# Transformer with binarised attention weights, layer norms and gated expert feed-forward blocks

A Trainium2 kernel in raw Bass, and a series of changes to it. Each change is traced through the code, then its result is given.

The kernel runs two rounds of layer norm, attention, a second layer norm with gate logits, a threshold search and an eight-expert feed-forward block, with the activations held in `xs`. Each engine has its own instruction stream, and hand-placed semaphores order the streams. A layer norm handles eight blocks of 512 columns: the scalar and vector engines normalise into `xn`, the tensor engine transposes into two alternating PSUM banks, the scalar engine writes the float16 high part `xh`, and the vector engine writes the remainder `xl`. Attention goes through steps of eight rows whose work items rotate over PSUM banks 0, 1 and 5. The second layer norm is spread over the last step by `closing`, with a tail for block 7, and its logits collect in PSUM bank 5 until the vector engine copies them to `lg`.

## The inputs

The reference program's inputs, by name, type and shape:

~~~text
L0_attn_a_x: float32 [16, 256, 128]
L0_attn_a_Wq: float32 [128, 128]
L0_attn_a_bq: float32 [128]
L0_attn_a_Wk: float32 [128, 128]
L0_attn_a_bk: float32 [128]
L0_attn_a_Wv: float32 [128, 128]
L0_attn_a_bv: float32 [128]
L0_attn_a_Wp: float32 [128, 128]
L0_attn_a_bp: float32 [128]
L0_attn_b_Wq: float32 [128, 128]
L0_attn_b_bq: float32 [128]
L0_attn_b_Wk: float32 [128, 128]
L0_attn_b_bk: float32 [128]
L0_attn_b_Wv: float32 [128, 128]
L0_attn_b_bv: float32 [128]
L0_attn_b_Wo: float32 [128, 128]
L0_attn_b_bo: float32 [128]
L0_attn_b_rel_emb: float32 [257, 8]
L0_ffn_gate_weight: float32 [8, 128]
L0_ffn_w1: float32 [8, 512, 128]
L0_ffn_b1: float32 [8, 512]
L0_ffn_w2: float32 [8, 128, 512]
L0_ffn_b2: float32 [8, 128]
~~~

## The kernel

This version passes the check below. Parts that the changes do not touch are left out, as marked.

~~~python
from contextlib import ExitStack
import concourse.bass as bass
from concourse import mybir
F32 = mybir.dt.float32
F16 = mybir.dt.float16
I32 = mybir.dt.int32
ALU = mybir.AluOpType
ACT = mybir.ActivationFunctionType
AX = mybir.AxisListType
P = 128
B, T, D = 16, 256, 128
NT = B * T
TILES = NT // P
HEADS, DH = 16, 8
G = 4
SLOTS = HEADS // G
KH = T // P
NB = 2
PAIRS = B // NB
GT = NB * T
QH = T // 2
QCOLS = NB * HEADS * QH
EXPERTS, HID = 8, 512
HC = HID // P
BLOCKS = NT // 512
GATED = 4 * 128 * 6
EPS = 1e-5
REL = 2 * T - 1
REL_MAX = 128
MROW = 24
MSCALE = 256.0
SCALE = float(DH) ** -0.5
ONE = 2
BLK = 10
# ... lines 35 to 93 left out
    def __init__(self, sem):
        self.cnt = sem("cnt")
        self.tot = sem("tot")
        self.step = sem("step")
        self.gate = sem("gate")
# ... lines 99 to 115 left out
def network(nc, x, wa, wb, bias_a, bias_b, bv_a, bv_b, bp_a, bp_b, rel, masks, ident, gate, w1, b1, w2, b2, out):
    with ExitStack() as ctx:
        def sb(name, shape, dt):
            return ctx.enter_context(nc.sbuf_tensor(name, shape, dt))
# ... lines 120 to 185 left out
        ps = ctx.enter_context(nc.psum_tensor("ps", [P, 8, 512], F32))
        def region(u):
            return ps[:, 2 + u % 3, :]
        def sem(phase):
            return lambda name: ctx.enter_context(nc.semaphore(f"{phase}_{name}"))
        su = Setup(sem("setup"))
        LN = [LayerNorm(sem(f"ln{n}")) for n in range(4)]
        AT = [Attention(sem(f"attn{n}")) for n in "ab"]
        TH = [Threshold(sem(f"thr{n}")) for n in range(2)]
        FF = [Experts(sem(f"ffn{n}")) for n in range(2)]
        out_done = ctx.enter_context(nc.semaphore("out_done"))
        block = ctx.enter_context(nc.Block())
        def heads(cols, b, slot):
            return cols.rearrange("p (g b s q) -> p g b s q", g=G, b=NB, s=SLOTS)[:, :, b, slot, :]
        def since(eng, sem, n):
            if not isinstance(n, int) or n > 0:
                eng.wait_ge(sem, n)
        @block.sync
        def _(sp):
# ... lines 205 to 214 left out
            for a in range(2):
                s = AT[a]
                if a == 0:
                    for dst, src in ((raw1, w1), (raw2, w2)):
                        sp.dma_start(dst, src).then_inc(FF[0].raw, 16)
                with sp.Fori(0, PAIRS // 2) as i:
                    for k in range(4):
# ... lines 222 to 224 left out
                if a == 1:
                    sp.wait_ge(s.s2, 32 * PAIRS)
                    for dst, src in ((raw1, w1), (raw2, w2)):
                        sp.dma_start(dst, src).then_inc(FF[1].raw, 16)
            sp.wait_ge(FF[1].gated, ONE + BLOCKS * EXPERTS)
            for n in range(4):
                sp.dma_start(out[:, 1024 * n:1024 * n + 1024], xs[:, 1024 * n:1024 * n + 1024]).then_inc(out_done, 16)
            sp.wait_ge(out_done, 64)
        QUERIES = range(4)
        KEYS_VALUES = range(4, 10)
        def beside(p, qh, projections, rel_on):
            t, pn = 2 * p + qh + 1, p + 1 + qh
            return [("relative", k, t) for k in range(16)] * rel_on + [("first", k, t) for k in range(16)] \
                + [("project", k, pn) for k in projections[:2]] + [("maxima", 0, t)] \
                + [("project", k, pn) for k in projections[2:]]
        def before(rel_on):
            return [("project", k, 0) for k in range(10)] + beside(0, -1, [], rel_on) + [("project", k, 1) for k in QUERIES]
        def portion(v, part, items, projections):
            early, late = len(projections[:2]), len(projections[2:])
            n = len(items) - early - late - 1
            if v < 6:
                c = 2 * v + part
                return range(n * c // 12, n * (c + 1) // 12 + (early + 1 if c == 11 else 0))
            n += early + 1
            return range(n + late * (v - 6) // 2, n + late * (v - 5) // 2) if part else []
        def bank(n):
            return ps[:, (0, 1, 5)[n % 3], :]
        def opening(work, count, first, rest):
            first(0)
            first(1)
            for n in (0, 1):
                rest(n)
                first(n + 2)
            for n in range(count):
                work(n)
                if 4 <= n < 10:
                    rest(n - 2)
                    if n < 8:
                        first(n)
        def closing(v, first, rest):
            if v == 0:
                first(0)
                first(1)
            else:
                rest(v - 1)
                if v < 6:
                    first(v + 1)
        def pe_setup(pe):
            pe.wait_ge(su.consts, 176)
            pe.wait_ge(su.weights, 48)
            for k in range(2 * BLK):
                raw = rawa if k < BLK else rawb
                if k == 0:
                    pe.wait_ge(su.binar, 1)
                if k >= 2:
                    pe.wait_ge(su.evac, k - 1)
                kk = k % BLK
                nc.tensor.transpose(ps[:, k % 2, 0:P], raw[:, kk * P:kk * P + P], ident32[:]).then_inc(su.tr, 1)
        def pe_ln(pe, s, after):
            banks = (0, 1) if after else (6, 7)
            def transposes(n):
                j = n % 2
                pe.wait_ge(s.normed, n + 1)
                pe.wait_ge(s.normed2, n + 1)
                since(pe, s.low, n - 1)
                for t in range(4):
                    m = nc.tensor.transpose(ps[:, banks[j], t * P:t * P + P], xn[after][:, j, t * P:t * P + P],
                                            ident32[:])
                m.then_inc(s.tr, 1)
            def logits(n):
                if not after:
                    return
                pe.wait_ge(s.low, n + 1)
                for t in range(4):
                    k = n * 4 + t
                    o = ps[:, 5, k * EXPERTS:(k + 1) * EXPERTS]
                    nc.tensor.matmul(o, xh[:, k * P:k * P + P], gth[:], start=True, stop=False)
                    nc.tensor.matmul(o, xh[:, k * P:k * P + P], gtl[:], start=False, stop=False)
                    m = nc.tensor.matmul(o, xl[:, k * P:k * P + P], gth[:], start=False, stop=True)
                m.then_inc(s.logit, 1)
            return transposes, logits
        def pe_attn(pe, a):
# ... lines 307 to 319 left out
            def prep(o, k, p):
                if k < 8:
# ... lines 322 to 324 left out
                    nc.tensor.matmul(o, wth[a][:, w], xl[:, tok], start=False, stop=False)
                    nc.tensor.matmul(o, wtl[a][:, w], xh[:, tok], start=False, stop=True).then_inc(s.proj, 1)
                else:
                    for j in range(2):
# ... lines 329 to 335 left out
            def relative(o, u, p, par, qh):
                kh, qc = u // 8, u % 8
                if u == 0:
                    pe.wait_ge(s.qm, 8 * p + 4 * qh + 4)
                cols = qm[par][:, qh * QCOLS:(qh + 1) * QCOLS]
                for j in range(16):
# ... lines 342 to 357 left out
            def first_pass(o, w, p, par, qh):
                b, slot, kh = w // 8, w // 2 % 4, w % 2
                if w == 0:
                    pe.wait_ge(s.split, 8 * (p + 1))
                    pe.wait_ge(s.qm, 8 * p + 4 * qh + 4)
                    if rel_on:
                        pe.wait_ge(s.e_high, 16 * (2 * p + qh + 1))
                scores(o, b, slot, kh, par, qh, False).then_inc(s.s1, 1)
            def max_transpose(o, t):
                pe.wait_ge(s.r2, t + 1)
                nc.tensor.transpose(o[:, 0:P], r2[:], ident32[:]).then_inc(s.rt, 1)
            def work(items, n, p, par, qh):
                if n >= 3:
                    left(*items[n - 3])
                kind, k, x = items[n]
                if kind == "project":
                    prep(bank(n), k, x)
                elif kind == "relative":
                    relative(bank(n), k, p, par, qh)
                elif kind == "first":
                    first_pass(bank(n), k, p, par, qh)
                else:
                    max_transpose(bank(n), x)
            def second_pass(v, t, par, qh):
# ... lines 382 to 386 left out
                for kh in range(KH):
# ... lines 388 to 390 left out
                    elif u >= 3:
                        pe.wait_ge(s.exp, 16 * t + u - 2)
                    scores(region(u), b, slot, kh, par, qh, True).then_inc(s.s2, 1)
            def pv(v, t, p, par):
                b, slot = v // 4, v % 4
# ... lines 396 to 406 left out
            def out_transpose(n):
                pe.wait_ge(s.o_copy, n + 1)
                since(pe, s.x_new, n)
                for slot in range(SLOTS):
                    m = nc.tensor.transpose(ps[:, 7, slot * QH:slot * QH + QH], osb[:, slot * QH:slot * QH + QH],
                                            ident32[:])
                m.then_inc(s.ot, 1)
            def back_transpose(n):
                pe.wait_ge(s.a, n + 1)
                nc.tensor.transpose(ps[:, 7, 0:P], asb[:], ident32[:]).then_inc(s.at, 1)
            def project(n):
                pe.wait_ge(s.at_copy, n + 1)
                nc.tensor.matmul(ps[:, 7, 0:P], ats[:], wpt[a][:], start=True, stop=True).then_inc(s.pp, 1)
            def step(p, par, qh, projections, first=False, last=False):
                t = 2 * p + qh
                pn, parn, qn = (p, par, 1) if qh == 0 else (p + 1, 1 - par, 0)
                items = beside(p, qh, projections, rel_on)
                for v in range(8):
                    second_pass(v, t, par, qh)
                    if v == 0 and not last:
                        if qh == 0:
                            pe.wait_ge(s.evac, 8 * PAIRS if isinstance(p, int) and p == PAIRS - 1 else 8 * p + 12)
                        else:
                            pe.wait_ge(s.v_out, 4 * (p + 2))
                    for part in range(2):
                        if part == 0 and not first:
                            if v == 0:
                                pv(7, t - 1, p if qh else p - 1, par if qh else 1 - par)
                            if v == 1:
                                out_transpose(2 * t - 1)
                            if v == 2:
                                back_transpose(2 * t - 1)
                            if v == 3:
                                project(2 * t - 1)
                        if part == 0 and v == 5:
                            out_transpose(2 * t)
                        if part == 1 and v:
                            pv(v - 1, t, p, par)
                        if part == 1 and v == 6:
                            back_transpose(2 * t)
                        if part == 1 and v == 7:
                            project(2 * t)
                        for n in portion(v, part, items, projections) if not last else []:
                            work(items, n, pn, parn, qn)
                    if last:
                        closing(v, *next_ln)
            items = before(rel_on)
            def begin(n):
                if n == 0:
                    pe.wait_ge(LN[2 * a].low, 1)
                if items[n] == ("project", 0, 1):
                    pe.wait_ge(LN[2 * a].low, 8)
                work(items, n, 0, 0, 0)
            next_ln = pe_ln(pe, LN[2 * a + 1], 1)
            opening(begin, len(items), *pe_ln(pe, LN[2 * a], 0))
            step(0, 0, 0, KEYS_VALUES, first=True)
            with pe.Fori(0, PAIRS // 2 - 1) as i:
                for par in range(2):
                    step(2 * i + par, par, 1, QUERIES)
                    step(2 * i + par + 1, 1 - par, 0, KEYS_VALUES)
            step(PAIRS - 2, 0, 1, [])
            step(PAIRS - 1, 1, 0, [])
            step(PAIRS - 1, 1, 1, [], last=True)
            t = 2 * PAIRS - 1
            pv(7, t, PAIRS - 1, 1)
            out_transpose(2 * t + 1)
            back_transpose(2 * t + 1)
            project(2 * t + 1)
            for stage in next_ln:
                stage(7)
        def pe_threshold(pe, s):
            pe.wait_ge(s.cnt, 1)
            nc.tensor.matmul(ps[:, 6, 0:1], ones16[:], cnt[:, 0:1], start=True, stop=True).then_inc(s.tot, 1)
            with pe.Fori(0, 15) as i:
                pe.wait_ge(s.cnt, 3 * i + 4)
                nc.tensor.matmul(ps[:, 6, 0:3], ones16[:], cnt[:], start=True, stop=True).then_inc(s.tot, 1)
            pe.wait_ge(s.cnt, 47)
            nc.tensor.matmul(ps[:, 6, 0:1], ones16[:], cnt[:, 0:1], start=True, stop=True).then_inc(s.tot, 1)
        def pe_ffn(pe, s, ln):
            def up(i, e):
                for c in range(HC):
                    n = HC * (EXPERTS * i + e) + c
                    since(pe, s.gelu, ONE + n - HC + 1)
                    w = slice(e * HID + c * P, e * HID + c * P + P)
                    tok = bass.ds(i * 512, 512)
                    nc.tensor.matmul(ps[:, c, :], w1h[:, w], xh[:, tok], start=True, stop=False)
                    nc.tensor.matmul(ps[:, c, :], w1h[:, w], xl[:, tok], start=False, stop=False)
                    nc.tensor.matmul(ps[:, c, :], w1l[:, w], xh[:, tok], start=False, stop=True).then_inc(s.mm1, 1)
            def down(i, e):
                n = EXPERTS * i + e
                hi, lo = ((hh, hl), (hh2, hl2))[e % 2]
                pe.wait_ge(s.low, ONE + HC * (n + 1))
                pe.wait_ge(s.high, HC * (n + 1))
                pe.wait_ge(s.gated, ONE + n - 1)
                for t in range(4):
                    for c in range(HC):
                        h = slice(c * 512 + t * P, c * 512 + t * P + P)
                        w = slice((e * HC + c) * P, (e * HC + c + 1) * P)
                        o = ps[:, 4 + e % 2, t * P:t * P + P]
                        nc.tensor.matmul(o, hi[:, h], w2h[:, w], start=c == 0, stop=False)
                        nc.tensor.matmul(o, hi[:, h], w2l[:, w], start=False, stop=False)
                        m = nc.tensor.matmul(o, lo[:, h], w2h[:, w], start=False, stop=c == HC - 1)
                m.then_inc(s.mm2, 1)
            def tokens(i, last):
                for e in range(1, EXPERTS + 1 - last):
                    up(i + e // EXPERTS, e % EXPERTS)
                    if e == 2:
                        pe.wait_ge(s.gst, i + 1)
                        pe.wait_ge(s.b2_used, ONE + i)
                        for t in range(4):
                            m = nc.tensor.transpose(ps[0:EXPERTS, 6, t * P:t * P + P],
# ... lines 518 to 546 left out
        def act_columns(act, s, k, tiles):
            act.wait_ge(s.col, k + 1)
            nc.scalar.activation(lnv[:, 3, tiles], lnv[:, 2, tiles], ACT.Sqrt).then_inc(s.sqrt, 1)
            act.wait_ge(s.cols, k + 1)
        def act_ln(act, s, after):
            banks = (0, 1) if after else (6, 7)
            def normalise(n):
                since(act, s.tr, n - 1)
                for t in range(2, 4):
                    k = n * 4 + t
                    m = nc.scalar.activation(xn[after][:, n % 2, t * P:t * P + P], xs[:, k * P:k * P + P], ACT.Identity,
                                             bias=lnv[:, 3, k:k + 1], scale=lnv[:, 7, k:k + 1])
                m.then_inc(s.normed2, 1)
            def high(n):
                act.wait_ge(s.tr, n + 1)
                nc.scalar.activation(xh[:, n * 512:n * 512 + 512], ps[:, banks[n % 2], :], ACT.Copy).then_inc(s.high, 1)
            return normalise, high
        def act_attn(act, a):
            s = AT[a]
            rel_on = a == 1
            def evacuate(o, k, p):
                act.wait_ge(s.proj, 8 * p + k + 1)
                since(act, s.split, 8 * p + k - 3)
                nc.scalar.activation(x32[:, k % 4, :], o, ACT.Identity, bias=qkb[a][:, k:k + 1])\
                  .then_inc(s.evac, 1)
            def relative_high(o, u, t, qh):
                kh, qc = u // 8, u % 8
                act.wait_ge(s.e, 16 * t + u + 1)
                if u == 0:
                    since(act, s.s2, 16 * (t - 1))
                src = o.rearrange("p (q n) -> p n q", q=16)
                dst = eh[qh][:, kh * QCOLS:(kh + 1) * QCOLS].rearrange("p (n q) -> p n q", q=QH)[
                    :, :, qc * 16:qc * 16 + 16]
                nc.scalar.activation(dst, src, ACT.Copy).then_inc(s.e_high, 1)
            def work(items, n, qh):
                kind, k, x = items[n]
                if kind == "project" and k < 8:
                    evacuate(bank(n), k, x)
                elif kind == "relative":
                    relative_high(bank(n), k, x, qh)
            def exponential(v, t):
                since(act, s.pv, 8 * t + v - 3)
                for kh in range(KH):
                    u = KH * v + kh
                    act.wait_ge(s.s2, 16 * t + u + 1)
                    nc.scalar.activation(pt[:, v % 4, 512 * kh:512 * kh + 512], region(u), ACT.Exp, scale=SCALE)\
                       .then_inc(s.exp, 1)
            def out_copy(n):
                act.wait_ge(s.pv, 4 * (n + 1))
                since(act, s.ot, n)
                nc.scalar.activation(osb[:], ps[:, 6, :], ACT.Copy).then_inc(s.o_copy, 1)
            def back_copy(n):
                act.wait_ge(s.at, n + 1)
                nc.scalar.activation(ats[:], ps[:, 7, 0:P], ACT.Copy).then_inc(s.at_copy, 1)
            def step(p, par, qh, projections, first=False, last=False):
                t = 2 * p + qh
                items = beside(p, qh, projections, rel_on)
                for v in range(8):
                    exponential(v, t)
                    if not first:
                        if v == 0:
                            out_copy(2 * t - 1)
                        if v == 2:
                            back_copy(2 * t - 1)
                    for part in range(2):
                        if part == 1 and v == 4:
                            out_copy(2 * t)
                        if part == 1 and v == 6:
                            back_copy(2 * t)
                        for n in portion(v, part, items, projections) if not last else []:
                            work(items, n, 1 - qh)
                    if last:
                        if v == 0:
                            act_columns(act, LN[2 * a + 1], 0, slice(0, TILES - 4))
                        closing(v, *next_ln)
            items = before(rel_on)
            next_ln = act_ln(act, LN[2 * a + 1], 1)
            act_columns(act, LN[2 * a], 0, slice(0, TILES))
            opening(lambda n: work(items, n, 0), len(items), *act_ln(act, LN[2 * a], 0))
            step(0, 0, 0, KEYS_VALUES, first=True)
            with act.Fori(0, PAIRS // 2 - 1) as i:
                for par in range(2):
                    step(2 * i + par, par, 1, QUERIES)
                    step(2 * i + par + 1, 1 - par, 0, KEYS_VALUES)
            step(PAIRS - 2, 0, 1, [])
            step(PAIRS - 1, 1, 0, [])
            step(PAIRS - 1, 1, 1, [], last=True)
            out_copy(4 * PAIRS - 1)
            back_copy(4 * PAIRS - 1)
            act_columns(act, LN[2 * a + 1], 1, slice(TILES - 4, TILES))
            for stage in next_ln:
                stage(7)
        def act_ffn(act, s):
            def gelu(i, e):
                for c in range(HC):
                    n = HC * (EXPERTS * i + e) + c
                    act.wait_ge(s.mm1, n + 1)
                    since(act, s.low, ONE + n - HC + 1)
                    nc.scalar.activation(h32[:, c * 512:c * 512 + 512], ps[:, c, :], ACT.Gelu_apprx_tanh,
                                         bias=b1s[:, e * HC + c:e * HC + c + 1]).then_inc(s.gelu, 1)
            gelu(0, 0)
            with act.Fori(0, BLOCKS - 1) as i:
                for e in range(1, EXPERTS + 1):
                    gelu(i + e // EXPERTS, e % EXPERTS)
            for e in range(1, EXPERTS):
                gelu(BLOCKS - 1, e)
        @block.scalar
        def _(act):
            act.wait_ge(su.weights, 48)
            act.wait_ge(su.ones, 5)
            nc.scalar.activation(sg, rawa, ACT.Sign).then_inc(su.sign, 1)
            for a in range(2):
                act_attn(act, a)
                act.wait_ge(FF[a].raw, 32)
                act.wait_ge(AT[a].s2, 32 * PAIRS)
                nc.scalar.activation(w1h, raw1, ACT.Copy).then_inc(FF[a].w_high, 1)
                nc.scalar.activation(w2h, raw2, ACT.Copy).then_inc(FF[a].w_high, 1)
                act_ffn(act, FF[a])
        def dve_setup(v):
            nc.vector.memset(vp[0][:], 0.0).then_inc(su.ones, 1)
            nc.vector.memset(vp[1][:], 0.0).then_inc(su.ones, 1)
            nc.vector.memset(ones16[:], 1.0).then_inc(su.ones, 1)
            v.wait_ge(su.ones, 3)
            for n in range(2):
                nc.vector.memset(vp[n][:].rearrange("p (n c) -> p n c", c=32)[:, :, 8:9], 1.0).then_inc(su.ones, 1)
            v.wait_ge(su.x, 64)
            with v.Fori(0, 4) as i:
                for k in range(8):
                    statistics(8 * i + k, LN[0])
            v.wait_ge(su.weights, 48)
            v.wait_ge(su.consts, 176)
            nc.vector.tensor_copy(ident16[:], ident32[:]).then_inc(su.alpha, 1)
            nc.vector.tensor_reduce(alpha[:], rawa.rearrange("p (n c) -> p n c", c=P), AX.X, ALU.add,
                                    apply_absolute_value=True).then_inc(su.alpha, 1)
            v.wait_ge(su.alpha, 2)
            nc.vector.tensor_scalar(alpha[:], alpha[:], 1.0 / D, None, ALU.mult).then_inc(su.alpha, 1)
            v.wait_ge(su.sign, 1)
            v.wait_ge(su.alpha, 3)
            nc.vector.tensor_tensor(sg, sg, rawa, ALU.subtract).then_inc(su.alpha, 1)
            v.wait_ge(su.alpha, 4)
            nc.vector.tensor_tensor(rawa, rawa, sg, ALU.add).then_inc(su.alpha, 1)
            v.wait_ge(su.alpha, 5)
            blocks = rawa.rearrange("p (n c) -> p n c", c=P)
            nc.vector.tensor_tensor(blocks, blocks, alpha[:].unsqueeze(2).broadcast_to([P, BLK, P]), ALU.mult)\
              .then_inc(su.binar, 1)
            for k in range(2 * BLK):
# ... lines 693 to 695 left out
                if kk < 9:
# ... lines 697 to 699 left out
                    nc.vector.tensor_tensor(wtl[a][:, w], src, wth[a][:, w], ALU.subtract).then_inc(su.evac, 1)
                else:
                    nc.vector.tensor_copy(wpt[a][:], src).then_inc(su.evac, 1)
            n = 5 + 18
# ... lines 704 to 712 left out
            nc.vector.scalar_tensor_tensor(out=relh[:], in0=tmp16[:, 0:REL], scalar=mask[:, 1:2], in1=rawr,
                                           op0=ALU.mult, op1=ALU.add).then_inc(su.split, 1)
        def statistics(k, s):
            nc.vector.bn_stats(stats[:, bass.ds(k, 1), :].rearrange("p a b -> p (a b)"), xs[:, bass.ds(k * P, P)])\
              .then_inc(s.stats, 1)
        def dve_columns(v, s, k, tiles):
            v.wait_ge(s.stats, tiles.stop)
            n = [11 * k]
            def link(m):
                n[0] += 1
                m.then_inc(s.rstd, 1)
                v.wait_ge(s.rstd, n[0])
            me, ve, mo, vo = (stats[:, tiles, j] for j in (1, 2, 4, 5))
            c = [lnv[:, j, tiles] for j in range(8)]
            link(nc.vector.tensor_tensor(c[0], me, mo, ALU.add))
            link(nc.vector.tensor_tensor(c[1], me, mo, ALU.subtract))
            link(nc.vector.tensor_tensor(c[4], ve, vo, ALU.add))
            link(nc.vector.tensor_scalar(c[0], c[0], 0.5, None, ALU.mult))
            link(nc.vector.tensor_tensor(c[1], c[1], c[1], ALU.mult))
            link(nc.vector.tensor_scalar(c[4], c[4], 1.0 / D, EPS, ALU.mult, ALU.add))
            nc.vector.scalar_tensor_tensor(out=c[2], in0=c[1], scalar=0.25, in1=c[4], op0=ALU.mult, op1=ALU.add)\
              .then_inc(s.col, 1)
            v.wait_ge(s.sqrt, k + 1)
            link(nc.vector.reciprocal(c[5], c[3]))
            v.wait_ge(s.col, k + 1)
            link(nc.vector.tensor_tensor(c[6], c[5], c[5], ALU.mult))
            link(nc.vector.tensor_tensor(c[6], c[6], c[2], ALU.mult))
            link(nc.vector.tensor_scalar(c[6], c[6], -0.5, 1.5, ALU.mult, ALU.add))
            link(nc.vector.tensor_tensor(c[7], c[6], c[5], ALU.mult))
            nc.vector.scalar_tensor_tensor(out=c[3], in0=c[0], scalar=-1.0, in1=c[7], op0=ALU.mult, op1=ALU.mult)\
              .then_inc(s.cols, 1)
        def dve_ln(v, s, after):
            banks = (0, 1) if after else (6, 7)
            def normalise(n):
                since(v, s.tr, n - 1)
                for t in range(2):
                    k = n * 4 + t
                    m = nc.vector.tensor_scalar(xn[after][:, n % 2, t * P:t * P + P], xs[:, k * P:k * P + P],
                                                lnv[:, 0, k:k + 1], lnv[:, 7, k:k + 1], ALU.subtract, ALU.mult)
                m.then_inc(s.normed, 1)
            def low(n):
                v.wait_ge(s.high, n + 1)
                nc.vector.tensor_tensor(xl[:, n * 512:n * 512 + 512], ps[:, banks[n % 2], :],
                                        xh[:, n * 512:n * 512 + 512], ALU.subtract).then_inc(s.low, 1)
            return normalise, low
        def dve_attn(v, a):
# ... lines 759 to 783 left out
            def relative_low(o, u, t, qh):
                kh, qc = u // 8, u % 8
                v.wait_ge(s.e_high, 16 * t + u + 1)
                src = o.rearrange("p (q n) -> p n q", q=16)
                hi, lo = (e[qh][:, kh * QCOLS:(kh + 1) * QCOLS].rearrange("p (n q) -> p n q", q=QH)[
                    :, :, qc * 16:qc * 16 + 16] for e in (eh, el))
                nc.vector.tensor_tensor(lo, src, hi, ALU.subtract).then_inc(s.e_low, 1)
            def reduce(o, w, t):
# ... lines 792 to 794 left out
                nc.vector.tensor_reduce(dst, o.rearrange("p (g q k) -> p g q k", g=G, k=32), AX.X, ALU.max,
                                        apply_transpose=True).then_inc(s.s1_used, 1)
                if w == 15:
                    v.wait_ge(s.s1_used, 16 * (t + 1))
                    nc.vector.tensor_tensor(r2[:], rmax[:, 0, :], rmax[:, 1, :], ALU.max).then_inc(s.r2, 1)
            def maxima(o, t):
                v.wait_ge(s.rt, t + 1)
                nc.vector.tensor_reduce(m3[:], o[:, 0:P].rearrange("p (k q) -> p q k", k=4), AX.X, ALU.max)\
                  .then_inc(s.m3, 1)
                v.wait_ge(s.m3, t + 1)
                nc.vector.tensor_scalar(m3h[:], m3[:], -1.0 / MSCALE, None, ALU.mult).then_inc(s.m3h, 1)
            def work(items, n, par, qh):
                kind, k, x = items[n]
                if kind == "project":
                    prep(bank(n), k, x, par)
                elif kind == "relative":
                    relative_low(bank(n), k, x, qh)
                elif kind == "first":
                    reduce(bank(n), k, x)
                else:
                    maxima(bank(n), x)
            def normalise(n):
                v.wait_ge(s.ot, n + 1)
                o = ps[:, 7, :].rearrange("p (h c) -> p h c", c=32)
                nc.vector.reciprocal(rden[:].unsqueeze(2), o[:, :, DH:DH + 1]).then_inc(s.rden, 1)
                v.wait_ge(s.rden, n + 1)
                nc.vector.tensor_tensor(asb[:].rearrange("p (h c) -> p h c", c=DH), o[:, :, 0:DH],
                                        rden[:].unsqueeze(2).broadcast_to([P, HEADS, DH]), ALU.mult).then_inc(s.a, 1)
            def residual(n, tile):
                v.wait_ge(s.pp, n + 1)
                xc = xs[:, bass.ds(tile * P, P)]
                nc.vector.tensor_tensor(xc, xc, ps[:, 7, 0:P], ALU.add).then_inc(s.x_new, 1)
            def after(n, tile):
                v.wait_ge(s.x_new, n + 1)
                statistics(tile, LN[2 * a + 1])
            def step(p, par, qh, projections, first=False, last=False):
                t = 2 * p + qh
                items = beside(p, qh, projections, rel_on)
                for c in range(8):
                    if not first:
                        if c == 1:
                            normalise(2 * t - 1)
                        if c == 3:
                            residual(2 * t - 1, 4 * (p if qh else p - 1) + 2 + (1 - qh))
                        if c in (1, 4):
                            after(2 * t - 2 + c // 4, 4 * (p if qh else p - 1) + c // 2 + (1 - qh))
                    if c == 5:
                        normalise(2 * t)
                    for part in range(2):
                        for n in portion(c, part, items, projections) if not last else []:
                            work(items, n, par if qh else 1 - par, 1 - qh)
                    if last:
                        if c == 0:
                            v.wait_ge(s.qm, 8 * PAIRS)
                            dve_columns(v, LN[2 * a + 1], 0, slice(0, TILES - 4))
                        closing(c, *next_ln)
                    if c == 7:
                        residual(2 * t, 4 * p + qh)
            items = before(rel_on)
            next_ln = dve_ln(v, LN[2 * a + 1], 1)
            dve_columns(v, LN[2 * a], 0, slice(0, TILES))
            opening(lambda n: work(items, n, items[n][2], 0), len(items), *dve_ln(v, LN[2 * a], 0))
            v.wait_ge(s.bias, 4)
            step(0, 0, 0, KEYS_VALUES, first=True)
            with v.Fori(0, PAIRS // 2 - 1) as i:
                for par in range(2):
                    step(2 * i + par, par, 1, QUERIES)
                    step(2 * i + par + 1, 1 - par, 0, KEYS_VALUES)
            step(PAIRS - 2, 0, 1, [])
            step(PAIRS - 1, 1, 0, [])
            step(PAIRS - 1, 1, 1, [], last=True)
            normalise(4 * PAIRS - 1)
            residual(4 * PAIRS - 1, 4 * PAIRS - 1)
            after(4 * PAIRS - 2, 4 * PAIRS - 3)
            after(4 * PAIRS - 1, 4 * PAIRS - 1)
            dve_columns(v, LN[2 * a + 1], 1, slice(TILES - 4, TILES))
            for stage in next_ln:
                stage(7)
            v.wait_ge(LN[2 * a + 1].logit, 8)
            nc.vector.tensor_copy(lg[:], ps[:, 5, 0:TILES * EXPERTS]).then_inc(LN[2 * a + 1].logit_out, 1)
        def dve_threshold(v, s):
            n = [0]
            def link(m):
                n[0] += 1
                m.then_inc(s.step, 1)
                v.wait_ge(s.step, n[0])
            neg, sgn, need, kth, reached = (tv[:, k:k + 1] for k in range(5))
            digits = tv[:, 5:8]
# ... lines 883 to 896 left out
            base = n[0]
            with v.Fori(0, 5) as i:
                for r in (3 * i, 3 * i + 1, 3 * i + 2):
                    v.wait_ge(s.step, base + 7 * r)
# ... lines 901 to 926 left out
        def dve_ffn(v, s, ln):
            def split(i, e):
                n = EXPERTS * i + e
                hi, lo = ((hh, hl), (hh2, hl2))[e % 2]
                v.wait_ge(s.mm2, ONE + n - 1)
                for c in range(HC):
                    v.wait_ge(s.high, HC * n + c + 1)
                    w = slice(c * 512, c * 512 + 512)
                    nc.vector.tensor_tensor(lo[:, w], h32[:, w], hi[:, w], ALU.subtract).then_inc(s.low, 1)
            def gated(i, e):
                v.wait_ge(s.mm2, ONE + EXPERTS * i + e + 1)
                v.wait_ge(s.gated, ONE + EXPERTS * i + e)
                if e == 0:
                    v.wait_ge(s.gst, i + 1)
                if e == 3:
                    v.wait_ge(s.b2_used, ONE + i + 1)
                for t in range(4):
                    xc = xs[:, bass.ds(i * 512 + t * P, P)]
# ... lines 945 to 948 left out
                if e == EXPERTS - 1 and ln:
                    v.wait_ge(s.gated, ONE + EXPERTS * (i + 1))
                    for t in range(4):
                        statistics(4 * i + t, ln)
            def tokens(i, last):
                v.wait_ge(s.gated, ONE + EXPERTS * i)
                nc.vector.tensor_copy(gst, lg[:, bass.ds(i * 32, 32)]).then_inc(s.gst, 1)
                for e in range(1, EXPERTS + 1 - last):
# ... lines 957 to 961 left out
                    if e == 3:
                        v.wait_ge(s.b2, i + 1)
                        v.wait_ge(s.gated, ONE + EXPERTS * i + 3)
                        xc = xs[:, bass.ds(i * 512, 512)]
                        nc.vector.tensor_tensor(xc, xc, ps[:, 7, :], ALU.add).then_inc(s.b2_used, 1)
            split(0, 0)
            with v.Fori(0, BLOCKS - 1) as i:
                tokens(i, False)
            tokens(BLOCKS - 1, True)
            gated(BLOCKS - 1, EXPERTS - 1)
        @block.vector
        def _(v):
            dve_setup(v)
            dve_attn(v, 0)
            v.wait_ge(LN[1].logit_out, 1)
            dve_threshold(v, TH[0])
            dve_ffn(v, FF[0], LN[2])
            v.wait_ge(FF[0].gated, ONE + BLOCKS * EXPERTS)
            dve_attn(v, 1)
            v.wait_ge(LN[3].logit_out, 1)
            dve_threshold(v, TH[1])
            dve_ffn(v, FF[1], None)
        @block.gpsimd
        def _(pool):
            nc.gpsimd.memset(zero32[:], 0.0).then_inc(su.ready, 1)
            nc.gpsimd.memset(zero16[:], 0.0).then_inc(su.ready, 1)
            for a in range(2):
                s = AT[a]
                if a:
                    pool.wait_ge(FF[0].mm2, ONE + BLOCKS * EXPERTS)
                nc.gpsimd.memset(share[:], 0.0).then_inc(su.ready, 1)
                pool.wait_ge(su.ready, 3 + a)
                def blocks(p, par):
                    since(pool, s.s2, 32 * (p - 1))
                    pool.wait_ge(s.split, 8 * p + SLOTS)
                    for qh in range(2):
                        for g in range(G):
                            rows = slice(32 * g, 32 * g + 32)
                            o = qh * QCOLS + g * QCOLS // G
                            for b in range(NB):
                                src = qs[rows, :].rearrange("p (s b h q) -> p s b h q", s=SLOTS, b=NB, h=2)[:, :, b, qh, :]
                                dst = qm[par][rows, o + b * SLOTS * QH:o + (b + 1) * SLOTS * QH].rearrange(
                                    "p (s q) -> p s q", s=SLOTS)
                                m = nc.gpsimd.tensor_tensor(
                                    dst, src, zero16[rows, :].unsqueeze(2).broadcast_to([32, SLOTS, QH]), ALU.add)
                            if g == 0:
                                nc.gpsimd.memset(qm[par][rows, o + QCOLS // G:o + QCOLS], 0.0)
                            m.then_inc(s.qm, 1)
                blocks(0, 0)
                pool.wait_ge(LN[2 * a].normed, 8)
                pool.wait_ge(LN[2 * a].normed2, 8)
                pool.wait_ge(s.qm, 8)
                for n in range(4):
                    xc = xs[:, 1024 * n:1024 * n + 1024].rearrange("p (t c) -> p t c", c=P)
                    nc.gpsimd.tensor_tensor(xc, xc, bp[a][:].unsqueeze(1).broadcast_to([P, 8, P]), ALU.add)\
                      .then_inc(s.bias, 1)
                pool.wait_ge(s.bias, 4)
                blocks(1, 1)
                with pool.Fori(1, PAIRS // 2) as i:
                    blocks(2 * i, 0)
                    blocks(2 * i + 1, 1)
                pool.wait_ge(FF[a].w_high, 2)
                nc.gpsimd.tensor_tensor(w1l, raw1, w1h, ALU.subtract).then_inc(FF[a].w_low, 1)
                nc.gpsimd.tensor_tensor(w2l, raw2, w2h, ALU.subtract).then_inc(FF[a].w_low, 1)
                f = FF[a]
                with pool.Fori(0, BLOCKS) as i:
                    for e in range(EXPERTS):
                        n = EXPERTS * i + e
                        hi = (hh, hh2)[e % 2]
                        pool.wait_ge(f.mm2, ONE + n - 1)
                        for c in range(HC):
                            w = slice(c * 512, c * 512 + 512)
                            pool.wait_ge(f.gelu, ONE + HC * n + c + 1)
                            nc.gpsimd.tensor_tensor(hi[:, w], h32[:, w], zero32[:].broadcast_to([P, 512]), ALU.add)\
                              .then_inc(f.high, 1)
def kernel(**inputs):
    import numpy as np
    import concourse.bacc as bacc
    from concourse.bass_utils import run_bass_kernel_spmd as run
    g = {k: np.asarray(v) for k, v in inputs.items()}
    def heads_rows(w):
        n = w.shape[1]
        r = w.reshape(SLOTS, G, DH, n)
        z = np.zeros((SLOTS, G, DH, n), w.dtype)
        return np.concatenate([r, r, r, z], axis=2).reshape(SLOTS, P, n).transpose(1, 0, 2)
    def weights(pre, last):
        q, k, v, p = (g[f"{pre}_W{n}"] for n in ("q", "k", "v", last))
        blocks = [heads_rows(q), heads_rows(k), v[:, None, :], p[:, None, :]]
        return np.ascontiguousarray(np.concatenate(blocks, axis=1).reshape(P, BLK * P))
    def qk_bias(pre):
        q = heads_rows(g[f"{pre}_bq"][:, None])[:, :, 0]
        k = heads_rows(g[f"{pre}_bk"][:, None])[:, :, 0].copy()
        k[MROW, :] = MSCALE
        return np.ascontiguousarray(np.concatenate([q, k], axis=1))
# ... lines 1056 to 1059 left out
    rel = np.tile(np.concatenate([rel, rel, rel, np.zeros_like(rel)], axis=0), (G, 1))
    arrays = {
# ... lines 1062 to 1064 left out
        "bv_a": np.tile(g["L0_attn_a_bv"][None, :], (P, 1)), "bv_b": np.tile(g["L0_attn_b_bv"][None, :], (P, 1)),
        "bp_a": np.tile(g["L0_attn_a_bp"][None, :], (P, 1)), "bp_b": np.tile(g["L0_attn_b_bo"][None, :], (P, 1)),
# ... lines 1067 to 1075 left out
    for name in list(arrays):
        arrays[name] = np.ascontiguousarray(arrays[name])
        args.append(nc.dram_tensor(name, arrays[name].shape, F32, kind="ExternalInput").ap())
    args.append(nc.dram_tensor("out", (P, NT), F32, kind="ExternalOutput").ap())
# ... lines 1080 to 1084 left out
~~~

## The check

Each version is built for the chip and then run in the instruction-level simulator with its race detector on. The run must end, and the outputs must be finite and agree with the reference within bounds. A version can fail by a data race (a PSUM bank conflict among them), a semaphore race, a deadlock, NaN or inf, wrong values, a read of memory that it has not written, or a refusal by the build. The simulator fills memory that was never written with NaN and refuses most reads of bytes that still belong to an earlier tile.

## Change 1, to the kernel above

~~~diff
--- before.py
+++ after.py
@@ -255,20 +255,19 @@
             for n in (0, 1):
                 rest(n)
                 first(n + 2)
-            for n in range(count):
+            for n in range(10):
                 work(n)
-                if 4 <= n < 10:
-                    rest(n - 2)
-                    if n < 8:
-                        first(n)
-        def closing(v, first, rest):
-            if v == 0:
-                first(0)
-                first(1)
-            else:
-                rest(v - 1)
-                if v < 6:
-                    first(v + 1)
+            for n in range(2, 8):
+                rest(n)
+                if n < 6:
+                    first(n + 2)
+            for n in range(10, count):
+                work(n)
+        def closing(v, first, rest, lag):
+            if v >= lag and v - lag < 7:
+                first(v - lag)
+            if v >= lag + 2:
+                rest(v - lag - 2)
         def pe_setup(pe):
             pe.wait_ge(su.consts, 176)
             pe.wait_ge(su.weights, 48)
@@ -449,7 +448,7 @@
                         for n in portion(v, part, items, projections) if not last else []:
                             work(items, n, pn, parn, qn)
                     if last:
-                        closing(v, *next_ln)
+                        closing(v, *next_ln, 1)
             items = before(rel_on)
             def begin(n):
                 if n == 0:
@@ -472,8 +471,11 @@
             out_transpose(2 * t + 1)
             back_transpose(2 * t + 1)
             project(2 * t + 1)
-            for stage in next_ln:
-                stage(7)
+            transposes, logits = next_ln
+            logits(5)
+            transposes(7)
+            logits(6)
+            logits(7)
         def pe_threshold(pe, s):
             pe.wait_ge(s.cnt, 1)
             nc.tensor.matmul(ps[:, 6, 0:1], ones16[:], cnt[:, 0:1], start=True, stop=True).then_inc(s.tot, 1)
@@ -618,7 +620,7 @@
                     if last:
                         if v == 0:
                             act_columns(act, LN[2 * a + 1], 0, slice(0, TILES - 4))
-                        closing(v, *next_ln)
+                        closing(v, *next_ln, 0)
             items = before(rel_on)
             next_ln = act_ln(act, LN[2 * a + 1], 1)
             act_columns(act, LN[2 * a], 0, slice(0, TILES))
@@ -633,6 +635,7 @@
             step(PAIRS - 1, 1, 1, [], last=True)
             out_copy(4 * PAIRS - 1)
             back_copy(4 * PAIRS - 1)
+            next_ln[1](6)
             act_columns(act, LN[2 * a + 1], 1, slice(TILES - 4, TILES))
             for stage in next_ln:
                 stage(7)
@@ -841,13 +844,16 @@
                     if c == 5:
                         normalise(2 * t)
                     for part in range(2):
-                        for n in portion(c, part, items, projections) if not last else []:
+                        row = list(portion(c, part, items, projections)) if not last else []
+                        if projections and row and items[row[-1]][0] == "maxima":
+                            row[-2:] = reversed(row[-2:])
+                        for n in row:
                             work(items, n, par if qh else 1 - par, 1 - qh)
                     if last:
                         if c == 0:
                             v.wait_ge(s.qm, 8 * PAIRS)
                             dve_columns(v, LN[2 * a + 1], 0, slice(0, TILES - 4))
-                        closing(c, *next_ln)
+                        closing(c, *next_ln, 0)
                     if c == 7:
                         residual(2 * t, 4 * p + qh)
             items = before(rel_on)
@@ -867,6 +873,7 @@
             residual(4 * PAIRS - 1, 4 * PAIRS - 1)
             after(4 * PAIRS - 2, 4 * PAIRS - 3)
             after(4 * PAIRS - 1, 4 * PAIRS - 1)
+            next_ln[1](6)
             dve_columns(v, LN[2 * a + 1], 1, slice(TILES - 4, TILES))
             for stage in next_ln:
                 stage(7)
~~~

The layer-norm stages in `opening` and `closing` are rescheduled with a per-engine lag and new tail calls, and the vector engine swaps `maxima` with the item before it. Two things are to be checked: whether every wait in the new orders on the three engines is met by work not queued behind it, and whether the swap keeps the counts guarding `bank(n)` and `x32` reuse valid.

In `opening` every engine queues `first(0)` to `first(3)`, `rest(0)` and `rest(1)`, items 0 to 9, then the other stages. Those items are `("project", k, 0)`, for which `begin` asks `low` 1, raised by `rest(0)`; `low` 8 is asked before `("project", 0, 1)`, behind all stages. In `closing`, scalar and vector row `v` needs `s.tr` at `v - 1`, from tensor row `v - 1`, and vector row `v` also needs `s.high` at `v - 1`, from scalar row `v`, whose `high` does not wait for that vector stage. Tensor row `v` needs `normed` and `normed2` at `v` and `low` at `v - 2`, all from rows up to `v - 1`. In the tails `high(6)` needs `tr` 7 from row 7, `low(6)` needs that `high`, and `logits(6)` that `low`. Each stage runs once per block, so the counts end at 8.

The swapped pair is `project` 1 or 5 and `maxima`. `max_transpose` waits for `s.r2`, from a `reduce` queued earlier, so `maxima` does not need that projection's vector part. Its bank is read by the scalar engine's `evacuate`, which has not moved. Projections keep their mutual order, so the `split` count `8 * p + k - 3` still guards the same `x32` slot.

Verdict: it passes the check.

Result: the version passed the check.

## Change 2, to the kernel above

~~~diff
--- before.py
+++ after.py
@@ -472,8 +472,11 @@
             out_transpose(2 * t + 1)
             back_transpose(2 * t + 1)
             project(2 * t + 1)
-            for stage in next_ln:
-                stage(7)
+            transposes, logits = next_ln
+            logits(5)
+            transposes(7)
+            logits(6)
+            logits(7)
         def pe_threshold(pe, s):
             pe.wait_ge(s.cnt, 1)
             nc.tensor.matmul(ps[:, 6, 0:1], ones16[:], cnt[:, 0:1], start=True, stop=True).then_inc(s.tot, 1)
~~~

The tensor engine's tail after the last `project` now calls `logits(5)`, `transposes(7)`, `logits(6)` and `logits(7)` in place of both stages for block 7. Two things are to be checked: whether `LN[2 * a + 1].logit` at 8 means that all eight blocks of logits are complete, and whether no matmul accesses `ps[:, 5, ...]` while the vector engine copies it to `lg`.

In the tensor engine's `closing`, `rest(v - 1)` for `v` from 1 to 7 already runs `logits(0)` to `logits(6)`, and each call raises `s.logit` once, so the count is 7 when the tail begins. The tail adds `logits(5)` for 8, `logits(6)` for 9 and `logits(7)` for 10. The count 8 is thus reached by a repeat of block 5, before `transposes(7)` has been issued.

The vector engine's last stage `low(7)` waits for `s.high` 8, and that `high(7)` waits for `s.tr` 8, so it is ordered behind `transposes(7)` and nothing later on the tensor engine. Next it meets `v.wait_ge(LN[2 * a + 1].logit, 8)`, already true, and copies `ps[:, 5, 0:TILES * EXPERTS]`. The repeated `logits(6)` is queued behind `transposes(7)`, its `s.low` 7 is long met, and it writes `ps[:, 5, 192:224]`.

No wait joins those matmuls to the copy, so write and read of bank 5 race. `logits(7)`, released by `low(7)`, is equally unordered and comes after `logits(6)`; its columns 224 to 255 can be missing from `lg`.

Verdict: it fails with a data race.

Result: the version failed with a data race.

~~~text
PsumBankConflict: PSUM bank conflict (core 0): DVE READ(ps) and the earlier PE WRITE(ps) both use PSUM bank 5, partitions 0-31, and nothing orders them: the earlier instruction is PE instruction #2224 and engine DVE is only synchronized with PE instructions through #2212. Two engines may not access one 2048-byte PSUM bank within the same 32-partition quadrant at the same time, reads included and whether or not their bytes overlap (here partitions 0-127 on PE and 0-127 on DVE): the bank is one single-ported RAM per partition and the hardware does not arbitrate. On trn2 the NEFF runs to completion and NRT reports TRAINIUM_NC_ERROR_TYPE_PSUM_COLLISION (NRT_EXEC_COMPLETED_WITH_ERR, code 1004), a colliding read can return corrupted data and a colliding Activation or DVE write is mostly dropped; measured for every pairing of a PE write, an Activation read or write and a DVE read or write in one block, clean across quadrants and across banks. Order the two with a semaphore wait, or put them on different banks. (neuron-cc's scheduler fences such pairs, in a pass concourse does not run; Tile serializes the accesses to each PSUM bank.)
[cut]
~~~

## Change 3, on top of change 1

~~~diff
--- before.py
+++ after.py
@@ -471,11 +471,8 @@
             out_transpose(2 * t + 1)
             back_transpose(2 * t + 1)
             project(2 * t + 1)
-            transposes, logits = next_ln
-            logits(5)
-            transposes(7)
-            logits(6)
-            logits(7)
+            for stage in next_ln:
+                stage(7)
         def pe_threshold(pe, s):
             pe.wait_ge(s.cnt, 1)
             nc.tensor.matmul(ps[:, 6, 0:1], ones16[:], cnt[:, 0:1], start=True, stop=True).then_inc(s.tot, 1)
~~~

The tensor engine's tail after the last `project` returns to a loop that calls `transposes(7)` and `logits(7)`, while the lagged `closing` stays. Two things are to be checked: whether `s.logit` reaches the 8 that the vector engine waits for before the copy to `lg`, and whether `closing` and the tail together write every block's logits in `ps[:, 5, ...]`.

The tensor engine calls `closing(v, *next_ln, 1)`, where `rest(v - lag - 2)` needs `v` of at least 3. Rows 3 to 7 therefore run `logits(0)` to `logits(4)`, and `s.logit` stands at 5. The tail's loop runs `transposes(7)` and `logits(7)`. Their waits are met: `s.low` 6 comes from `low(5)` in the vector engine's row 7, and `s.low` 8 from its tail calls `low(6)` and `low(7)`. The last call raises `s.logit` to 6.

The vector engine then reaches `v.wait_ge(LN[2 * a + 1].logit, 8)`. This semaphore belongs to one layer norm, all its `logits` calls have been issued, and the count stays two short. `dve_threshold`, `dve_ffn` and `dve_attn(v, 1)` are queued behind that wait and never start, so the run cannot end: it deadlocks.

The two missing increments are blocks 5 and 6, tiles 20 to 27, which are columns 160 to 223 of `ps[:, 5, ...]`. `closing` and the tail leave them without this layer norm's logits. That second fault does not come to light, because the vector engine is parked in front of the copy to `lg`.

Verdict: it deadlocks.

Result: the version deadlocked.

~~~text
DeadlockException: Deadlock detected!
simulate(): machine quiescent with 21 timeline(s) still parked — deadlock:
  core 0 I-10293: parked on SemWait { wait: SyncWait { sync_type: semaphore, id: 232, ant_name: Some("ffn0_mm1"), wait_mode: sem_ge_imm, wait_value: Some(1), wait_reg: None }, receive_overhead_ns: 8 }
  core 0 I-10295: parked on DeviceAcquire { device: Engine { engine: Activation, component: WAIT_STAGE }, role: OTHER, parts: DeviceParts { mask: 65535, mode: 0 } }
  core 0 I-10297: parked on DeviceAcquire { device: Engine { engine: Activation, component: WAIT_STAGE }, role: OTHER, parts: DeviceParts { mask: 65535, mode: 0 } }
  core 0 I-117: parked on SemWait { wait: SyncWait { sync_type: semaphore, id: 204, ant_name: Some("attnb_m3h"), wait_mode: sem_ge_reg, wait_value: None, wait_reg: Some("SP_tmp_114") }, receive_overhead_ns: 0 }
[cut]
~~~
